# A change to a kernel

A Trainium2 kernel in raw Bass. Each change is traced through the code before it is run; then its result is given, and at the end why.

## The inputs

From the reference program:

~~~python
kernel_name = 'mk_perceiver_d2_seqx_r4_f9bd15'
~~~

The reference program's inputs, by name, type and shape:

~~~text
x: float32 [16, 64, 256]
ctx_1024: float32 [16, 256, 256]
L0_xattn_Wv: float32 [256, 256]
L0_xattn_Wk: float32 [256, 256]
L0_xattn_Wq: float32 [256, 256]
L0_xattn_Wo: float32 [256, 256]
L0_xattn_bo: float32 [256]
L0_attn_Wq: float32 [256, 256]
L0_attn_Wk: float32 [256, 256]
L0_attn_Wv: float32 [256, 256]
L0_attn_Wgamma: float32 [256, 16]
L0_attn_Wf1: float32 [256, 16]
L0_attn_Wf2: float32 [16, 256]
L0_attn_Wog1: float32 [256, 16]
L0_attn_Wog2: float32 [16, 256]
L0_attn_norm_w: float32 [256]
L0_attn_Wo: float32 [256, 256]
L0_ffn_wq: float32 [256, 256]
L0_ffn_bq: float32 [256]
L0_ffn_wk: float32 [256, 256]
L0_ffn_bk: float32 [256]
L0_ffn_wv: float32 [256, 256]
L0_ffn_bv: float32 [256]
L0_ffn_wo: float32 [256, 256]
L0_ffn_bo: float32 [256]
L0_ffn_ln1_g: float32 [256]
L0_ffn_ln1_b: float32 [256]
L0_ffn_ln2_g: float32 [256]
L0_ffn_ln2_b: float32 [256]
L0_ffn_wr: float32 [256, 8]
L0_ffn_w1: float32 [8, 256, 1024]
L0_ffn_b1: float32 [8, 1024]
L0_ffn_w2: float32 [8, 1024, 256]
L0_ffn_b2: float32 [8, 256]
L1_xattn_w_proj: float32 [256, 256]
L1_xattn_b_proj: float32 [256]
L1_attn_W_DQ: float32 [256, 64]
L1_attn_W_UQ: float32 [64, 256]
L1_attn_W_QR: float32 [64, 128]
L1_attn_W_DKV: float32 [256, 64]
L1_attn_W_UK: float32 [64, 256]
L1_attn_W_UV: float32 [64, 256]
L1_attn_W_KR: float32 [256, 8]
L1_attn_W_O: float32 [256, 256]
L1_ffn_W_base: float32 [256, 256]
L1_ffn_b_base: float32 [256]
L1_ffn_W_enc: float32 [8, 256, 64]
L1_ffn_b_enc: float32 [8, 64]
L1_ffn_W_dec: float32 [8, 64, 256]
L1_ffn_b_dec: float32 [8, 256]
L1_ffn_W_down: float32 [8, 256, 64]
L1_ffn_b_down: float32 [8, 64]
L1_ffn_W_up: float32 [8, 64, 256]
L1_ffn_b_up: float32 [8, 256]
L1_ffn_connected_idx: int32 [8]
~~~

## The kernel

This version passes the check below. Parts that the changes do not touch are left out, as marked.

~~~python
from contextlib import ExitStack
import concourse.bass as bass
from concourse import mybir
ALU = mybir.AluOpType
ACT = mybir.ActivationFunctionType
F32 = mybir.dt.float32
BF16 = mybir.dt.bfloat16
I32 = mybir.dt.int32
U32 = mybir.dt.uint32
AX = mybir.AxisListType
P = 128
B = 16
T = 64
S = 256
D = 256
H = 16
HD = D // H
KD = D // P
TOK = B * T
NT = TOK // P
HH = H // KD
VA = HD + 1
EPS = 1e-5
ONE = 1
# ... lines 25 to 31 left out
        self.nc, self.stage, self.stack, self.sems = nc, stage, ExitStack(), []
# ... lines 33 to 38 left out
    def sb(self, name, shape, dtype=F32):
        return self.stack.enter_context(self.nc.sbuf_tensor(f"{self.stage}_{name}", shape, dtype))
    def ps(self, name, shape, dtype=F32):
        return self.stack.enter_context(self.nc.psum_tensor(f"{self.stage}_{name}", shape, dtype))
    def sem(self, name):
        self.sems.append(Scope.pool.pop(0))
        return self.sems[-1]
# ... lines 46 to 56 left out
        for sem in ended:
# ... lines 58 to 64 left out
    for sem in Scope.pool:
        nc.gpsimd.sem_inc(sem, ONE)
class Steps:
    def __init__(self, eng, sem, start=0):
        self.eng, self.sem, self.start, self.n = eng, sem, start, 0
# ... lines 70 to 73 left out
def norm_stage(nc, stage, src, ident, eps, xnT=None, gain=None, shift=None, keep=None, product=None, heads_out=None, add_to=None):
    with Scope(nc, stage) as sc:
# ... lines 76 to 85 left out
        with sc.block() as block:
            @block.vector
            def _(dve):
# ... lines 89 to 96 left out
                with dve.Fori(0, NT // 2) as two:
                    t = 2 * two
                    def take_product(j):
# ... lines 100 to 103 left out
                        else:
                            for b in range(2):
                                for e in range(2):
                                    ins = nc.vector.tensor_copy(heads_out[e * T:(e + 1) * T, bass.ds(2 * t + 2 * j + b, 1), :, e * HD:(e + 1) * HD],
# ... lines 108 to 132 left out
            def _(pe):
                with pe.Fori(0, NT // 2) as two:
# ... lines 135 to 141 left out
                    if product is not None:
                        weights, bias, ones = product
# ... lines 144 to 152 left out
            def _(act):
                act.wait_ge(var_done, ONE + NT)
                nc.scalar.activation(std[:, :], meanvar[:, :, 1], ACT.Sqrt, bias=eps[:, 0:1]).then_inc(std_done, 1)
                with act.Fori(0, NT // 2) as two:
                    t = 2 * two
                    for j in range(2):
# ... lines 159 to 163 left out
                        if gain is None:
                            ins = nc.scalar.activation(xnt[:, j, :, :], xnt_ps[j][:, :, :], ACT.Copy)
                        else:
                            for k in range(KD):
                                ins = nc.scalar.activation(xnt[:, j, k, :], xnt_ps[j][:, k, :], ACT.Identity, scale=gain[:, k:k + 1], bias=shift[:, k:k + 1] if shift is not None else 0.0)
                        ins.then_inc(xnt_ready, 1)
def project_stage(nc, stage, jobs):
    N = 512
    with Scope(nc, stage) as sc:
        RING = 4
# ... lines 174 to 176 left out
        with sc.block() as block:
# ... lines 178 to 186 left out
            def _(act):
                for n, ((parts, outs), cols) in enumerate(work):
                    act.wait_ge(acc_mm, ONE + n + 1)
                    for out, func, bias in outs:
                        ins = nc.scalar.activation(out[:, cols], acc[n % RING][0:out.shape[0], :], func, **({} if bias is None else {"bias": bias}))
# ... lines 192 to 194 left out
def recurrence_inputs_stage(nc, stage, r, same_head, gate):
    N = 512
# ... lines 197 to 233 left out
def recurrence_stage(nc, stage, r, same_head, head_of, diag, history, spare):
    U = 8
    V = 4
    TURNS = T // U
    with Scope(nc, stage) as sc:
# ... lines 239 to 244 left out
        o_ps = sc.ps("o_ps", [P, 8, HH, U])
        par_ps = [sc.ps(f"par_ps{i}", [P, 2 * KD, B, U]) for i in range(2)]
        update = sc.ps("update", [P, KD, B, HD])
        cleared, par_ready, v_ready, o_mm, o_taken = (sc.sem(n) for n in ("cleared", "par_ready", "v_ready", "o_mm", "o_taken"))
        t_ready, faded_ready, u_mm, upd_ready, state_ready, q_ready = ([sc.sem(f"{n}{m}") for m in range(KD)] for n in (
# ... lines 250 to 252 left out
        with sc.block() as block:
# ... lines 254 to 285 left out
            def _(pool):
# ... lines 287 to 290 left out
                def query(t, m):
# ... lines 292 to 294 left out
                    nc.gpsimd.tensor_tensor(q_in[t % 2][m][:, :, :], state[t % 2][m][:, :, :], row("q", t, m), ALU.mult).then_inc(q_ready[m], 1)
# ... lines 296 to 304 left out
            def _(pe):
                def values(t, m):
                    pe.wait_ge(v_ready, ONE + HD * (t // V + 1))
# ... lines 308 to 313 left out
                def output(t, m):
                    pe.wait_ge(q_ready[m], ONE + t + 1)
# ... lines 316 to 337 left out
            def _(act):
# ... lines 339 to 343 left out
                def value_rows(n):
# ... lines 345 to 348 left out
                    for i in range(HD):
                        nc.scalar.activation(v_in[n % 4][:, :, :, :, i].rearrange("p t m b -> p (m b) t"), v, ACT.Copy, scale=diag[:, i:i + 1]).then_inc(v_ready, 1)
# ... lines 351 to 353 left out
                for turn in range(TURNS):
# ... lines 355 to 359 left out
                    nc.scalar.activation(history[:, :, :, U * turn:U * turn + U], o_ps[:, 0:4, :, :], ACT.Copy).then_inc(o_taken, 1)
def regroup_stage(nc, stage, history, ident, gate, gated):
    with Scope(nc, stage) as sc:
        h_ps = [sc.ps(f"h_ps{i}", [T, 4, B // 2, HD]) for i in range(4)]
        h_mm, h_taken = sc.sem("h_mm"), sc.sem("h_taken")
        work = [(m, bh, h4) for m in range(KD) for bh in range(2) for h4 in range(2)]
        with sc.block() as block:
# ... lines 367 to 375 left out
            def _(dve):
                for n, (m, bh, h4) in enumerate(work):
                    dve.wait_ge(h_mm, ONE + n + 1)
                    cols = slice(m * P + h4 * 4 * HD, m * P + (h4 + 1) * 4 * HD)
                    for j in range(2):
                        rows = slice(j * T, (j + 1) * T)
                        tiles = slice(bh * 4, bh * 4 + 4)
                        ins = nc.vector.tensor_tensor(gated[rows, tiles, cols].rearrange("p t (h d) -> p t h d", h=4),
                                                      h_ps[n % 4][:, :, j::2, :].rearrange("p h b d -> p b h d"),
                                                      gate[rows, tiles, cols].rearrange("p t (h d) -> p t h d", h=4), ALU.mult)
                    ins.then_inc(h_taken, 1)
def load_stage(nc, stage, tiles, d, loaded):
    with Scope(nc, stage) as sc:
        with sc.block() as block:
            @block.sync
            def _(sp):
                for name, tile in tiles.items():
                    src = d[name]
                    if len(tile.shape) == 3 and len(src.shape) == 2:
                        src = src.rearrange("(k p) n -> p k n", p=P)
                    sp.dma_start(tile[tuple(slice(None) for _ in tile.shape)], src).then_inc(loaded, 16)
                sp.wait_ge(loaded, ONE + 16 * len(tiles))
def fill_stage(nc, stage, tile, value):
    with Scope(nc, stage) as sc:
        filled = sc.sem("filled")
        with sc.block() as block:
# ... lines 402 to 408 stand in the diff
        ctxT = [sc.sb(f"ctxT{j}", [P, KD, S]) for j in range(NB)]
        ctx = None if projected else [sc.sb(f"ctx{j}", [P, 2, D]) for j in range(NB)]
        keysT = [sc.sb(f"keysT{j}", [P, KD, S]) for j in range(2)] if projected else ctxT
        vals = [sc.sb(f"vals{j}", [P, 2, 2, 8, 32]) for j in range(2)]
        qpair = [sc.sb(f"qpair{j}", [P, KD, 2, 2, T]) for j in range(2)]
# ... lines 414 to 430 stand in the diff
        def transposed(n, r):
# ... lines 432 to 446 stand in the diff
            return w_ps[place[what] % 3]
        with sc.block() as block:
            @block.sync
            def _(sp):
                for n in range(B):
                    if n >= NB:
                        if projected:
                            sp.wait_ge(v_mm, ONE + n - NB + 1)
                        else:
                            sp.wait_ge(v_ready, ONE + 2 * (n - NB + 1))
                            sp.wait_ge(s_mm, ONE + 4 * (n - NB + 1))
                    sp.dma_start(ctxT[n % NB][:, :, :], ctxT_d[n].rearrange("(k p) s -> p k s", p=P)).then_inc(ctx_in[n % NB], 16)
                    if ctx is not None:
                        sp.dma_start(ctx[n % NB][:, :, :], ctx_d[n].rearrange("(k p) s -> p k s", p=P)).then_inc(ctx_in[n % NB], 16)
            @block.gpsimd
            def _(pool):
                def queries(t):
                    if t >= 2:
                        pool.wait_ge(s_mm, ONE + 4 * (2 * t - 2))
                    for e in range(2):
                        nc.gpsimd.tensor_scalar(qpair[t % 2][:, :, :, e, :], QT[:, :, t * P:(t + 1) * P].rearrange("p m (j q) -> p m j q", j=2), par_q[:, e:e + 1], None, ALU.mult).then_inc(q_ready, 1)
                def take_values(n):
                    pool.wait_ge(*loaded(n))
                    if n >= 2:
# ... lines 471 to 476 stand in the diff
                pool.wait_ge(zeroed, ONE + 2)
                if not projected:
                    take_values(0)
                for n in range(B):
                    if n % 2 == 0 and n // 2 + 1 < NT:
# ... lines 482 to 487 stand in the diff
                    u = place[what]
# ... lines 489 to 501 stand in the diff
                            mm = nc.tensor.matmul(acc[:, c * D:(c + 1) * D], ctxT[n % NB][:, k, c * P:(c + 1) * P], WvT[:, k, :], start=(k == 0), stop=(k == KD - 1))
                    mm.then_inc(v_mm, 1)
                def scores(n):
                    t, j = n // 2, n % 2
                    pe.wait_ge(q_ready, ONE + 2 * t + 2)
                    if projected:
                        pe.wait_ge(k_ready, ONE + n + 1)
                    else:
                        pe.wait_ge(*loaded(n))
                    if n >= 1:
                        pe.wait_ge(exp_done, ONE + 4 * n)
                    keys = keysT[n % len(keysT)]
                    for m in range(KD):
                        for r in range(4):
                            rows = slice(32 * r, 32 * r + 32)
                            mm = nc.tensor.matmul(s_ps[r][:, m, :], qpair[t % 2][rows, m, j, :, :], keys[rows, m, :], start=True, stop=True)
                            if m == KD - 1:
                                mm.then_inc(s_mm, 1)
                def transposes(n, r):
                    acc = work_bank((n, r))
                    pe.wait_ge(exp_done, ONE + 4 * n + r + 1)
                    for m in range(KD):
                        for c in range(2):
                            mm = nc.tensor.transpose(acc[:, (2 * m + c) * P:(2 * m + c + 1) * P], prob[n % 2][:, r, m, c * P:(c + 1) * P], ident[:, :])
                    mm.then_inc(pt_mm, 1)
                def values(n):
                    t, j = n // 2, n % 2
                    pe.wait_ge(v_ready, ONE + 2 * n + 2)
                    if j == 0 and t >= 1:
                        pe.wait_ge(heads_ready, ONE + t)
# ... lines 532 to 543 stand in the diff
                    acc = work_bank(("out", t))
# ... lines 545 to 564 stand in the diff
                def take_keys(n):
                    act.wait_ge(k_mm, ONE + n + 1)
                    if n >= 2:
                        act.wait_ge(s_mm, ONE + 4 * (n - 1))
                    nc.scalar.activation(keysT[n % 2][:, :, :], bank(("k", n))[:, :].rearrange("p (m s) -> p m s", m=KD), ACT.Copy).then_inc(k_ready, 1)
# ... lines 570 to 576 stand in the diff
                        nc.scalar.activation(vals[n % 2][:, e, :, :, e * HD:(e + 1) * HD].rearrange("p c i d -> p (c i) d"),
                                             bank(("v", n))[:, :].rearrange("p (i e d) -> p i e d", e=2, d=HD)[:, :, e, :], ACT.Copy).then_inc(v_ready, 1)
                def exps(n, r):
                    act.wait_ge(max_ready, ONE + 4 * n + r + 1)
# ... lines 581 to 607 stand in the diff
                    dve.wait_ge(s_mm, ONE + 4 * n + r + 1)
                    if n >= 2:
                        dve.wait_ge(exp_done, ONE + 4 * (n - 2) + r + 1)
                    nc.vector.tensor_reduce(negmax[n % 2][:, r, :], s_ps[r][:, :, :], AX.X, ALU.max, negate=True).then_inc(max_ready, 1)
                def take_transposed(n, r):
                    dve.wait_ge(pt_mm, ONE + 4 * n + r + 1)
# ... lines 614 to 640 stand in the diff
    single = limit is not None
    G = 4 if single else KD
    with Scope(nc, stage) as sc:
        top = sc.sb("top", [P, 4, 8])
        den = [sc.sb(f"den{j}", [P, 4, 8]) for j in range(2)]
        rden = [sc.sb(f"rden{j}", [P, 4, 8]) for j in range(2)]
        shifted = [sc.sb(f"shifted{r}", [P, 8, T]) for r in range(4)]
        prob = [sc.sb(f"prob{j}", [P, 16, 2, T]) for j in range(2)]
        probT = [sc.sb(f"probT{j}", [P, 16, P]) for j in range(2)]
        headsT = sc.sb("headsT", [P, 2, KD, P])
        s_ps = [sc.ps(f"s_ps{r}", [P, 8, T]) for r in range(4)]
        pt_ps = [sc.ps(f"pt_ps{i}", [P, 4, P]) for i in range(2)]
        o_ps = sc.ps("o_ps", [P, 2, KD, P])
        out_ps = sc.ps("out_ps", [P, 2, D])
        (s_mm, top_ready, shifted_ready, exp_done, den_ready, rden_ready, p_ready, pt_mm, pt_ready, pv_mm, heads_ready, out_mm, x_added) = (sc.sem(n) for n in (
            "s_mm", "top_ready", "shifted_ready", "exp_done", "den_ready", "rden_ready", "p_ready", "pt_mm", "pt_ready", "pv_mm", "heads_ready", "out_mm", "x_added"))
# ... lines 657 to 664 left out
        with sc.block() as block:
            @block.tensor
            def _(pe):
                def scores(u):
                    if u >= 1:
                        pe.wait_ge(shifted_ready, ONE + 4 * u)
                    for i in range(2):
                        for g in range(G):
                            for j in range(2):
                                b = 4 * u + 2 * i + j
                                for r in range(4):
                                    rows = slice(32 * r, 32 * r + 32)
# ... lines 677 to 681 left out
                                    if i == 1 and g == G - 1 and j == 1:
                                        mm.then_inc(s_mm, 1)
                def transposes(u, n):
                    pe.wait_ge(p_ready, ONE + 4 * u + (2 * (n // 2) + 2 if single else n + 1))
                    if 4 * u + n >= 2:
                        pe.wait_ge(pt_ready, ONE + 4 * u + n - 1)
                    for i in range(4):
                        mm = nc.tensor.transpose(pt_ps[n % 2][:, i, :], prob[u % 2][:, 4 * n + i, :, :], ident[:, :])
                    mm.then_inc(pt_mm, 1)
                def values(u):
                    pe.wait_ge(pt_ready, ONE + 4 * u + 4)
                    if u >= 1:
                        pe.wait_ge(heads_ready, ONE + u)
# ... lines 695 to 702 left out
                    mm.then_inc(pv_mm, 1)
                def output(u):
                    pe.wait_ge(heads_ready, ONE + u + 1)
                    if u >= 1:
                        pe.wait_ge(x_added, ONE + u)
# ... lines 708 to 712 left out
                    mm.then_inc(out_mm, 1)
# ... lines 714 to 724 left out
            def _(pool):
                for u in range(NU):
                    for r in range(4):
                        pool.wait_ge(rden_ready, ONE + 4 * u + r + 1)
                        nc.gpsimd.tensor_tensor(of_bank(u, r), of_bank(u, r), rden[u % 2][:, r, :].unsqueeze(2).to_broadcast([P, 8, T]), ALU.mult).then_inc(p_ready, 1)
            @block.scalar
            def _(act):
                def exps(u, r):
                    act.wait_ge(shifted_ready, ONE + 4 * u + r + 1)
                    if u >= 2:
                        act.wait_ge(pt_mm, ONE + 4 * (u - 1))
                    nc.scalar.activation(of_bank(u, r), shifted[r][:, :, :], ACT.Exp, scale=scale).then_inc(exp_done, 1)
                def take_transposed(u, n):
                    act.wait_ge(pt_mm, ONE + 4 * u + n + 1)
                    if u >= 2:
                        act.wait_ge(pv_mm, ONE + u - 1)
                    nc.scalar.activation(probT[u % 2][:, 4 * n:4 * n + 4, :], pt_ps[n % 2][:, :, :], ACT.Copy).then_inc(pt_ready, 1)
                def take_heads(u):
                    act.wait_ge(pv_mm, ONE + u + 1)
                    if u >= 1:
                        act.wait_ge(out_mm, ONE + u)
                    nc.scalar.activation(headsT[:, :, :, :], o_ps[:, :, :, :], ACT.Copy).then_inc(heads_ready, 1)
# ... lines 747 to 759 left out
            def _(dve):
                def maxima(u, r):
                    dve.wait_ge(s_mm, ONE + 4 * u + r + 1)
                    nc.vector.tensor_reduce(top[:, r, :], s_ps[r][:, :, :], AX.X, ALU.max).then_inc(top_ready, 1)
# ... lines 764 to 777 left out
                def reciprocals(u, r):
                    dve.wait_ge(den_ready, ONE + 4 * u + r + 1)
                    if u >= 2:
                        dve.wait_ge(p_ready, ONE + 4 * (u - 2) + r + 1)
                    nc.vector.reciprocal(rden[u % 2][:, r, :], den[u % 2][:, r, :]).then_inc(rden_ready, 1)
                def add(u):
                    dve.wait_ge(out_mm, ONE + u + 1)
                    nc.vector.tensor_tensor(X[:, 2 * u:2 * u + 2, :], out_ps[:, :, :], X[:, 2 * u:2 * u + 2, :], ALU.add).then_inc(x_added, 1)
# ... lines 786 to 802 left out
def queries_keys_stage(nc, stage, xnT, wq, bq, wk, bk, par, QT, keys):
    N = 512
    work = [(m, c) for m in range(KD) for c in range(TOK // N)]
    with Scope(nc, stage) as sc:
        q_ps = [sc.ps(f"q_ps{i}", [P, N]) for i in range(4)]
        k_ps = [sc.ps(f"k_ps{i}", [P, N]) for i in range(4)]
        q_mm, k_mm, q_ready, k_ready = (sc.sem(n) for n in ("q_mm", "k_mm", "q_ready", "k_ready"))
# ... lines 810 to 829 left out
E = 8
# ... lines 831 to 834 left out
def routing_stage(nc, stage, hT, wr, upto, all_ones, expert_ids, slot, slot_kept, weight):
    with Scope(nc, stage) as sc:
# ... lines 837 to 854 left out
        with sc.block() as block:
# ... lines 856 to 874 left out
            def _(dve):
# ... lines 876 to 878 left out
                for t in range(NT):
                    ins = nc.vector.max(best[:, t, :], logits[:, t, :])
                step.link(ins)
                for t in range(NT):
                    ins = nc.vector.max_index(best_id[:, t, :], best[:, t, :], logits[:, t, :])
# ... lines 884 to 927 left out
def experts_stage(nc, stage, w1_d, w2_d, buf_d, y_d, w1, w2, w_in, b1, b2, ones, gain, shift, ident):
    with Scope(nc, stage) as sc:
        rows = [sc.sb(f"rows{j}", [P, 2, D]) for j in range(2)]
# ... lines 931 to 940 left out
        with sc.block() as block:
# ... lines 942 to 991 left out
            def _(act):
                with act.Fori(0, E // 2) as two:
                    for j in range(2):
                        act.wait_ge(xt_mm, ONE + 2 * two + j + 1)
                        act.wait_ge(h_mm, ONE + NH * 2 * two)
                        for k in range(KD):
                            ins = nc.scalar.activation(rowsT[j][:, k, :], xt_ps[j][:, k, :], ACT.Identity, scale=gain[:, k:k + 1], bias=shift[:, k:k + 1])
# ... lines 999 to 1005 left out
            def _(dve):
                with dve.Fori(0, E // 2) as two:
                    for j in range(2):
                        dve.wait_ge(y_mm, ONE + 2 * two)
                        for i in range(NH):
                            dve.wait_ge(h_mm, ONE + NH * (2 * two + j) + i + 1)
                            for f in range(2):
                                ins = nc.vector.tensor_scalar(hidden[j][:, 2 * i + f, :], h_ps[i][:, f, :], b1[:, bass.ds(2 * two + j, 1), 2 * i + f], 0.0, ALU.add, ALU.max)
# ... lines 1014 to 1017 left out
def combine_stage(nc, stage, X, Y, y_d, slot, weight):
    RING = 4
# ... lines 1020 to 1102 left out
R = 64
N2 = NA // 2
def losses_stage(nc, stage, xnT, encT, w_dec, b_dec, loss):
    N = 512
    work = [(n, m, c) for n2 in range(N2) for m in range(KD) for c in range(TOK // N) for n in (2 * n2, 2 * n2 + 1)]
    RING = 4
    with Scope(nc, stage) as sc:
# ... lines 1110 to 1113 left out
        with sc.block() as block:
            @block.tensor
            def _(pe):
                for i, (n, m, c) in enumerate(work):
                    if i >= RING:
                        pe.wait_ge(diff_ready, ONE + i - RING + 1)
                    rows = slice(n % 2 * R, (n % 2 + 1) * R)
                    nc.tensor.matmul(r_ps[i % RING][:, :], w_dec[rows, n // 2, m * P:(m + 1) * P], encT[rows, n // 2, c * N:(c + 1) * N], start=True, stop=True).then_inc(r_mm, 1)
            @block.vector
            def _(dve):
                def total(i):
# ... lines 1125 to 1127 left out
                    nc.vector.tensor_reduce(loss[:, n, m, bs], square[i % RING][:, :].rearrange("p (b t) -> p b t", t=T), AX.X, ALU.add).then_inc(sum_ready, 1)
                for i, (n, m, c) in enumerate(work):
# ... lines 1130 to 1132 left out
                    nc.vector.scalar_tensor_tensor(diff[i % RING][:, :], r_ps[i % RING][:, :], b_dec[:, m, n:n + 1], xnT[:, m, c * N:(c + 1) * N], ALU.add, ALU.subtract).then_inc(diff_ready, 1)
# ... lines 1134 to 1144 left out
def choose_stage(nc, stage, loss, ones, adapter_ids, connected, b_up, b_base, pick, pick_rows, bias):
    with Scope(nc, stage) as sc:
# ... lines 1147 to 1152 left out
        l_mm, dve_step = sc.sem("l_mm"), sc.sem("dve_step")
# ... lines 1154 to 1157 left out
        with sc.block() as block:
            @block.tensor
            def _(pe):
                nc.tensor.matmul(l_ps[:, :, :, :], ones[:, :], loss[:, :, :, :], start=True, stop=True).then_inc(l_mm, 1)
            @block.vector
            def _(dve):
# ... lines 1164 to 1180 left out
                for i in range(2):
                    rows = slice(i * R, (i + 1) * R)
# ... lines 1183 to 1187 left out
def adapted_stage(nc, stage, X, xnT, midT, pick_rows, bias, w_base, w_up, ident, outT, out_d):
    N = 512
    work = [(m, c) for c in range(TOK // N) for m in range(KD)]
    with Scope(nc, stage) as sc:
        o_ps = [sc.ps(f"o_ps{i}", [P, N]) for i in range(len(work))]
        picked, o_mm, o_ready, stored = (sc.sem(n) for n in ("picked", "o_mm", "o_ready", "stored"))
        with sc.block() as block:
            @block.gpsimd
            def _(pool):
                for j in range(N2):
                    mid = midT[:, j, :].rearrange("p (b t) -> p b t", b=B)
                    nc.gpsimd.tensor_tensor(mid, mid, pick_rows[:, j, :].unsqueeze(2).to_broadcast([P, B, T]), ALU.mult).then_inc(picked, 1)
# ... lines 1200 to 1216 left out
            def _(dve):
                for i, (m, c) in enumerate(work):
                    dve.wait_ge(o_mm, ONE + i + 1)
                    bs = slice(c * (N // T), (c + 1) * (N // T))
                    nc.vector.tensor_tensor(outT[:, m, c * N:(c + 1) * N].rearrange("p (b t) -> p b t", t=T), o_ps[i][:, :].rearrange("p (b t) -> p b t", t=T),
                                            bias[:, m, bs].unsqueeze(2).to_broadcast([P, N // T, T]), ALU.add).then_inc(o_ready, 1)
            @block.sync
            def _(sp):
                for i, (m, c) in enumerate(work):
                    sp.wait_ge(o_ready, ONE + i + 1)
                    sp.dma_start(out_d[m * P:(m + 1) * P, c * N:(c + 1) * N], outT[:, m, c * N:(c + 1) * N]).then_inc(stored, 16)
                sp.wait_ge(stored, ONE + 16 * len(work))
def model(nc, d, out):
    with Scope(nc, "all") as sc:
# ... lines 1231 to 1237 stand in the diff
        QT = sc.sb("QT", [P, KD, TOK])
        C_WoT = sc.sb("C_WoT", [P, KD, D])
        C_bo = sc.sb("C_bo", [1, D])
        expert_ids = sc.sb("expert_ids", [P, E])
        l0 = sc.stack.enter_context(Scope(nc, "l0"))
        names = ["A_WkT", "A_WvT", "A_WqT", "A_WoT", "R_Wq", "R_Wk", "R_Wv", "R_Wg", "R_Wo", "R_Wf1", "R_Wog1", "B_Wq", "B_Wk", "B_Wv", "B_Wo", "B_wr"]
        W = {n: l0.sb(n, [P, KD, d[n].shape[1]]) for n in names}
        rows = {n: l0.sb(n, list(d[n].shape)) for n in ["A_bo", "R_Wf2", "R_Wog2", "R_gain", "same_head", "head_of", "diag", "B_g1", "B_s1", "B_g2", "B_s2", "B_bq", "B_bk", "B_bv", "B_bo", "B_b2"]}
        upto = l0.sb("upto", [P, P], BF16)
        all_ones = l0.sb("all_ones", [P, P], BF16)
        b1 = l0.sb("b1", [P, E, KF])
        w1 = [l0.sb(f"w1_{j}", [P, KD, FF]) for j in range(2)]
        w2 = [l0.sb(f"w2_{j}", [P, KF, D]) for j in range(2)]
        w_in = [sc.stack.enter_context(nc.semaphore(f"w_in{j}")) for j in range(2)]
        loaded, cst = (sc.stack.enter_context(nc.semaphore(n)) for n in ("loaded", "cst"))
        start_semaphores(nc, sc.stack)
        with sc.block() as block:
# ... lines 1255 to 1261 stand in the diff
                    n += 16
                for j in range(2):
                    sp.dma_start(w1[j][:, :, :], d["B_w1"][j].rearrange("(k p) f -> p k f", p=P)).then_inc(w_in[j], 16)
                    sp.dma_start(w2[j][:, :, :], d["B_w2"][j].rearrange("(k p) f -> p k f", p=P)).then_inc(w_in[j], 16)
                sp.wait_ge(loaded, n)
            @block.vector
            def _(dve):
                nc.vector.memset(eps[:, :], EPS).then_inc(cst, 1)
                nc.vector.memset(ones[:, :], 1.0).then_inc(cst, 1)
                nc.vector.memset(all_ones[:, :], 1.0).then_inc(cst, 1)
        def dump(X=X):
            stored = sc.sem("stored")
            with sc.block() as block:
                @block.sync
                def _(sp):
                    sp.dma_start(out.rearrange("(t p) d -> p t d", p=P), X[:, :, :]).then_inc(stored, 16)
# ... lines 1278 to 1284 stand in the diff
            r = {n: rs.sb(n, [P, KD, TOK]) for n in ("q", "q_sig", "k", "k_sig", "v", "f", "gamma", "a")}
            low_f = rs.sb("low_f", [HD, TOK])
            low_g = rs.sb("low_g", [HD, TOK])
            gate = rs.sb("gate", [P, NT, D])
            history = r["q_sig"].rearrange("p m (a t) -> p (m a) t", t=T).rearrange("p (c h) t -> p c h t", c=4)
            gated = r["k_sig"].rearrange("p m (t d) -> p (m t) d", d=D)
            norm_stage(nc, "n1", X, ident, eps, xnT)
            project_stage(nc, "p1", [([(W[w][:, k, :], xnT[:, k, :]) for k in range(KD)], [(low[:, :], ACT.Copy, None)]) for w, low in (("R_Wf1", low_f), ("R_Wog1", low_g))])
            project_stage(nc, "p2",
                          half_jobs(W["R_Wq"], xnT, lambda m: [(r["q"][:, m, :], ACT.Copy, None), (r["q_sig"][:, m, :], ACT.Sigmoid, None)])
                          + half_jobs(W["R_Wk"], xnT, lambda m: [(r["k"][:, m, :], ACT.Copy, None), (r["k_sig"][:, m, :], ACT.Sigmoid, None)])
                          + half_jobs(W["R_Wv"], xnT, lambda m: [(r["v"][:, m, :], ACT.Copy, None)])
                          + half_jobs(W["R_Wg"], xnT, lambda m: [(r["gamma"][:, m, :], ACT.Sigmoid, None)])
                          + [([(rows["R_Wf2"][:, m * P:(m + 1) * P], low_f)], [(r["f"][:, m, :], ACT.Sigmoid, None)]) for m in range(KD)])
            token_product_stage(nc, "p3", low_g, rows["R_Wog2"][:, :], gate, ACT.Sigmoid)
            recurrence_inputs_stage(nc, "p4", r, rows["same_head"], gate)
# ... lines 1301 to 1305 left out
        with Scope(nc, "ffn") as fs:
            Y = fs.sb("Y", [P, NT, D])
            keys = fs.sb("keys", [P, KD, B, 2, T])
            vals = fs.sb("vals", [P, B, HH, 2 * HD])
# ... lines 1310 to 1313 left out
            batch_attention_stage(nc, "a1", Y, QT, keys, vals, ident, W["B_Wo"], rows["B_bo"], ones)
# ... lines 1315 to 1323 left out
            norm_stage(nc, "n6", Y, ident, eps, xnT=xnT, gain=rows["B_g2"], shift=rows["B_s2"], keep=xn)
            routing_stage(nc, "m1", xnT, W["B_wr"], upto, all_ones, expert_ids, slot, slot_kept, weight)
            scatter_stage(nc, "m2", xn, slot_kept, zeros, buf_d)
            experts_stage(nc, "m3", d["B_w1"], d["B_w2"], buf_d, y_d, w1, w2, w_in, b1, rows["B_b2"], ones, rows["B_g2"], rows["B_s2"], ident)
            combine_stage(nc, "m4", X, Y, y_d, slot, weight)
        if STOP == 3:
# ... lines 1330 to 1336 stand in the diff
            def weight(name, shape):
                return ms.sb(name, shape)
            small = {n: ms.sb(n, shape) for n, shape in dict(D_low=[P, KD, P], D_KR=[P, KD, 2 * P], D_UQ=[P, 2 * G4 * P], D_UK=[P, G4 * P], D_UV=[P, D], D_WO=[P, KD, D],
                                                              D_cos=[P, T], D_sin=[P, T], D_limit=[P, T]).items()}
            w_loaded = ms.sem("loaded")
            lowT = ms.sb("lowT", [P, TOK])
            Q, Q_swap, K = (ms.sb(n, [P, G4, TOK]) for n in ("Q", "Q_swap", "K"))
            KR, KR_swap = (ms.sb(n, [P, TOK]) for n in ("KR", "KR_swap"))
            vals = ms.sb("vals", [P, B, HH, 2 * HD])
            load_stage(nc, "l8", small, d, w_loaded)
            fill_stage(nc, "f8", vals[:, :, :, :], 0.0)
            norm_stage(nc, "n8", X, ident, eps, xnT=xnT)
            project_stage(nc, "p8", half_jobs(small["D_low"], xnT, lambda m: [(lowT[:, :], ACT.Copy, None)])
                          + half_jobs(small["D_KR"], xnT, lambda m: [((KR, KR_swap)[m][:, :], ACT.Copy, None)]))
# ... lines 1351 to 1357 left out
        with Scope(nc, "ada") as fs:
# ... lines 1359 to 1362 left out
            w_loaded = fs.sem("loaded")
# ... lines 1364 to 1367 left out
            bias = fs.sb("bias", [P, KD, B])
            outT = fs.sb("outT", [P, KD, TOK])
            load_stage(nc, "l12", small, d, w_loaded)
            norm_stage(nc, "n12", X, ident, eps, xnT=xnT)
            project_stage(nc, "p12", half_jobs(small["F_enc"], xnT, lambda j: [(encT[:, j, :], ACT.Relu, small["F_benc"][:, j:j + 1])])
                          + half_jobs(small["F_down"], xnT, lambda j: [(midT[:, j, :], ACT.Relu, small["F_bdown"][:, j:j + 1])]))
            losses_stage(nc, "p13", xnT, encT, small["F_dec"], small["F_bdec"], loss)
            choose_stage(nc, "p14", loss, ones, expert_ids, connected, small["F_bup"], small["F_bbase"], pick, pick_rows, bias)
            adapted_stage(nc, "p15", X, xnT, midT, pick_rows, bias, small["F_base"], small["F_up"], ident, outT, out)
STOP = 6
def kernel(**inputs):
    import numpy as np
    import concourse.bacc as bacc
    from concourse.bass_utils import run_bass_kernel_spmd
    f = {k: np.asarray(v) for k, v in inputs.items()}
    p = np.arange(P)
    a = {
        "x": f["x"].reshape(TOK, D),
# ... lines 1386 to 1392 stand in the diff
        "diag": (p[:, None] % HD == np.arange(HD)).astype(np.float32),
        "R_Wq": f["L0_attn_Wq"], "R_Wk": f["L0_attn_Wk"], "R_Wv": f["L0_attn_Wv"], "R_Wg": np.repeat(f["L0_attn_Wgamma"], HD, axis=1), "R_Wo": f["L0_attn_Wo"],
        "R_Wf1": f["L0_attn_Wf1"], "R_Wog1": f["L0_attn_Wog1"], "R_Wf2": f["L0_attn_Wf2"], "R_Wog2": f["L0_attn_Wog2"],
        "upto": np.triu(np.ones((P, P))).astype("bfloat16"), "expert_ids": np.tile(np.arange(E, dtype=np.float32), (P, 1)),
        "B_wr": f["L0_ffn_wr"], "B_w1": f["L0_ffn_w1"], "B_w2": f["L0_ffn_w2"], "B_b2": f["L0_ffn_b2"].reshape(1, E, D),
# ... lines 1398 to 1402 left out
        "C_WoT": f["L1_xattn_w_proj"].T, "C_bo": f["L1_xattn_b_proj"].reshape(1, D),
    }
    def slots(w, lo):
        out = np.zeros((w.shape[0], H, 32), np.float32)
# ... lines 1407 to 1410 left out
    HR = HD // 2
# ... lines 1412 to 1418 left out
    sin[HD:HD + HR] = np.repeat(np.sin(angle), 2, axis=0) * np.tile([[-1.0], [1.0]], (HR // 2, 1))
    a |= {
# ... lines 1421 to 1425 left out
        "D_cos": np.tile(cos, (4, 1)), "D_sin": np.tile(sin, (4, 1)),
        "D_limit": np.tile(np.where(np.tri(T) > 0, 80.0, -1000.0).astype(np.float32), (2, 1)),
# ... lines 1428 to 1443 left out
~~~

## The check

Each version is built for the chip and then run in the instruction-level simulator with its race detector on. The run must end, and the outputs must be finite and agree with the reference within bounds. A version can fail by a data race, a semaphore race, a deadlock, NaN or inf, wrong values, a read of memory that it has not written, or a refusal by the build. The simulator fills memory that was never written with NaN and refuses most reads of bytes that still belong to an earlier tile.

## Change 1, to the kernel above

~~~diff
--- before.py
+++ after.py
@@ -402,7 +402,7 @@
             @block.gpsimd
             def _(pool):
                 nc.gpsimd.memset(tile, value).then_inc(filled, 1)
-def context_attention_stage(nc, stage, X, QT, par_q, own, ident, ctxT_d, ctx_d, WkT, WvT, WoT, bo, ones):
+def context_attention_stage(nc, stage, X, QT, par_q, half, twice, ident, ctxT_d, ctx_d, WkT, WvT, WoT, bo, ones):
     NB = 3
     projected = WkT is not None
     with Scope(nc, stage) as sc:
@@ -414,17 +414,20 @@
         negmax = [sc.sb(f"negmax{j}", [P, 4, KD]) for j in range(2)]
         prob = [sc.sb(f"prob{j}", [P, 4, KD, S]) for j in range(2)]
         probT = [sc.sb(f"probT{j}", [P, 4, KD, 2, P]) for j in range(2)]
-        rden = sc.sb("rden", [P, 2 * KD, T])
+        den = [sc.sb(f"den{j}", [P, KD, 4]) for j in range(2)]
+        rden = [sc.sb(f"rden{j}", [P, KD, 4]) for j in range(2)]
+        spread = [sc.sb(f"spread{j}", [P, KD, 4, 2 * HD]) for j in range(2)]
+        factor = sc.sb("factor", [P, 2 * KD, T])
         headsT = sc.sb("headsT", [P, 2 * KD, T])
         s_ps = [sc.ps(f"s_ps{r}", [P, KD, S]) for r in range(4)]
         w_ps = [sc.ps(f"w_ps{i}", [P, 512]) for i in range(3)]
         o_ps = sc.ps("o_ps", [P, 2, 2 * KD, T])
         ctx_in = [sc.sem(f"ctx_in{j}") for j in range(NB)]
-        (zeroed, k_mm, k_ready, v_mm, v_ready, q_ready, s_mm, max_ready, exp_done, pt_mm, pt_dve, pt_act, pv_mm, rden_ready, heads_ready, out_mm, x_added) = (sc.sem(n) for n in (
+        (zeroed, k_mm, k_ready, v_mm, v_ready, q_ready, s_mm, max_ready, exp_done, pt_mm, pt_dve, pt_act, pv_mm, rden_ready, spread_ready, factor_ready, heads_ready, out_mm, x_added) = (sc.sem(n) for n in (
             "zeroed", "k_mm", "k_ready", "v_mm", "v_ready", "q_ready", "s_mm", "max_ready", "exp_done", "pt_mm", "pt_dve", "pt_act", "pv_mm",
-            "rden_ready", "heads_ready", "out_mm", "x_added"))
+            "rden_ready", "spread_ready", "factor_ready", "heads_ready", "out_mm", "x_added"))
         loads = 16 if projected else 32
-        on_act = (3,) if projected else (1, 3)
+        on_act = (3,)
         on_dve = tuple(r for r in range(4) if r not in on_act)
         def loaded(n):
             return ctx_in[n % NB], ONE + loads * (n // NB + 1)
@@ -432,15 +435,15 @@
             done, mine = (pt_act, on_act) if r in on_act else (pt_dve, on_dve)
             return done, ONE + len(mine) * n + mine.index(r) + 1
         uses = []
-        for n in range(-1, B):
-            if projected and n + 1 < B:
-                uses += [(("k", n + 1), (k_ready, ONE + n + 2)), (("v", n + 1), (v_ready, ONE + 2 * n + 4))]
-            if n < 0:
-                continue
+        def projections(n):
+            return [(("k", n), (k_ready, ONE + n + 1)), (("v", n), (v_ready, ONE + 2 * n + 2))] if projected and n < B else []
+        uses += projections(0) + projections(1)
+        for n in range(B):
             for r in range(4):
+                uses.append(((n, r), transposed(n, r)))
                 if r == 1 and n % 2 == 0 and n > 0:
                     uses.append((("out", n // 2 - 1), (x_added, ONE + n // 2)))
-                uses.append(((n, r), transposed(n, r)))
+            uses += projections(n + 2)
         uses.append((("out", NT - 1), (x_added, ONE + NT)))
         place = {what: u for u, (what, _) in enumerate(uses)}
         def bank(what):
@@ -471,6 +474,12 @@
                         pool.wait_ge(pv_mm, ONE + n - 1)
                     for e in range(2):
                         nc.gpsimd.tensor_copy(vals[n % 2][:, e, :, :, e * HD:(e + 1) * HD], ctx[n % NB][:, :, :].rearrange("p c (i e d) -> p c i e d", e=2, d=HD)[:, :, :, e, :]).then_inc(v_ready, 1)
+                def spread_out(n):
+                    pool.wait_ge(rden_ready, ONE + n + 1)
+                    if n >= 2:
+                        pool.wait_ge(pv_mm, ONE + n - 1)
+                    nc.gpsimd.tensor_tensor(spread[n % 2][:, :, :, :].rearrange("p m r d -> p (m r) d"), rden[n % 2][:, :, :].rearrange("p m r -> p (m r)").unsqueeze(2).to_broadcast([P, 4 * KD, 2 * HD]),
+                                            half[:, :].unsqueeze(1).to_broadcast([P, 4 * KD, 2 * HD]), ALU.mult).then_inc(spread_ready, 1)
                 queries(0)
                 for j in range(2):
                     nc.gpsimd.memset(vals[j][:, :, :, :, :], 0.0).then_inc(zeroed, 1)
@@ -482,6 +491,7 @@
                         queries(n // 2 + 1)
                     if not projected and n + 1 < B:
                         take_values(n + 1)
+                    spread_out(n)
             @block.tensor
             def _(pe):
                 def work_bank(what):
@@ -489,13 +499,14 @@
                     if u >= 3:
                         pe.wait_ge(*uses[u - 3][1])
                     return w_ps[u % 3]
-                def project(n):
+                def keys_of(n):
                     pe.wait_ge(*loaded(n))
                     acc = work_bank(("k", n))
                     for m in range(KD):
                         for k in range(KD):
                             mm = nc.tensor.matmul(acc[:, m * S:(m + 1) * S], WkT[:, k, m * P:(m + 1) * P], ctxT[n % NB][:, k, :], start=(k == 0), stop=(k == KD - 1))
                     mm.then_inc(k_mm, 1)
+                def values_of(n):
                     acc = work_bank(("v", n))
                     for c in range(2):
                         for k in range(KD):
@@ -532,12 +543,14 @@
                     for r in (2, 3):
                         pe.wait_ge(*transposed(n, r))
                     for m in range(KD):
-                        for what in range(2):
-                            for e in range(2):
-                                for c in range(2):
-                                    for r in range(4):
-                                        mm = nc.tensor.matmul(o_ps[32 * r:32 * r + 32, what, 2 * m + j, :], own[:, e, :] if what else vals[n % 2][:, e, c, 4 * m + r, :],
-                                                              probT[n % 2][:, r, m, c, e * T:(e + 1) * T], start=(e == c == 0), stop=(e == c == 1))
+                        for e in range(2):
+                            for c in range(2):
+                                for r in range(4):
+                                    nc.tensor.matmul(o_ps[32 * r:32 * r + 32, 0, 2 * m + j, :], vals[n % 2][:, e, c, 4 * m + r, :],
+                                                     probT[n % 2][:, r, m, c, e * T:(e + 1) * T], start=(e == c == 0), stop=(e == c == 1))
+                    pe.wait_ge(spread_ready, ONE + n + 1)
+                    for m in range(KD):
+                        mm = nc.tensor.matmul(o_ps[:, 1, 2 * m + j, :], spread[n % 2][:, m, :, :], twice[:, :], start=True, stop=True)
                     mm.then_inc(pv_mm, 1)
                 def output(t):
                     pe.wait_ge(heads_ready, ONE + t + 1)
@@ -545,20 +558,22 @@
                     for k in range(KD):
                         nc.tensor.matmul(acc[:, 0:D], headsT[:, 2 * k:2 * k + 2, :], WoT[:, k, :], start=(k == 0), stop=False)
                     nc.tensor.matmul(acc[:, 0:D], ones[0:1, :], bo[0:1, :], start=False, stop=True).then_inc(out_mm, 1)
-                if projected:
-                    project(0)
+                for n in range(2 if projected else 0):
+                    keys_of(n)
+                    values_of(n)
                 scores(0)
                 for n in range(B):
-                    if projected and n + 1 < B:
-                        project(n + 1)
-                    for r in range(3):
+                    for r in range(4):
+                        transposes(n, r)
                         if r == 1 and n % 2 == 0 and n > 0:
                             output(n // 2 - 1)
-                        transposes(n, r)
                     if n + 1 < B:
                         scores(n + 1)
-                    transposes(n, 3)
+                    if projected and n + 2 < B:
+                        keys_of(n + 2)
                     values(n)
+                    if projected and n + 2 < B:
+                        values_of(n + 2)
                 output(NT - 1)
             @block.scalar
             def _(act):
@@ -570,7 +585,7 @@
                 def take_values(n):
                     act.wait_ge(v_mm, ONE + n + 1)
                     if n < 2:
-                        act.wait_ge(zeroed, ONE + n + 1)
+                        act.wait_ge(zeroed, ONE + 2)
                     else:
                         act.wait_ge(pv_mm, ONE + n - 1)
                     for e in range(2):
@@ -581,27 +596,31 @@
                     if n >= 2:
                         act.wait_ge(pt_mm, ONE + 4 * (n - 2) + r + 1)
                     for m in range(KD):
-                        ins = nc.scalar.activation(prob[n % 2][:, r, m, :], s_ps[r][:, m, :], ACT.Exp, bias=negmax[n % 2][:, r, m:m + 1])
+                        ins = nc.scalar.activation(prob[n % 2][:, r, m, :], s_ps[r][:, m, :], ACT.Exp, bias=negmax[n % 2][:, r, m:m + 1], accum_out=den[n % 2][:, m, r:r + 1])
                     ins.then_inc(exp_done, 1)
                 def take_transposed(n, r):
                     act.wait_ge(pt_mm, ONE + 4 * n + r + 1)
                     if n >= 2:
                         act.wait_ge(pv_mm, ONE + n - 1)
                     nc.scalar.activation(probT[n % 2][:, r, :, :, :], bank((n, r))[:, :].rearrange("p (m c q) -> p m c q", m=KD, c=2), ACT.Copy).then_inc(pt_act, 1)
-                if projected:
-                    take_keys(0)
-                    take_values(0)
+                for n in range(2 if projected else 0):
+                    take_keys(n)
+                    take_values(n)
+                for r in range(4):
+                    exps(0, r)
                 for n in range(B):
-                    exps(n, 0)
-                    exps(n, 1)
-                    if projected and n + 1 < B:
-                        take_keys(n + 1)
-                    exps(n, 2)
-                    if projected and n + 1 < B:
-                        take_values(n + 1)
-                    exps(n, 3)
                     for r in on_act:
                         take_transposed(n, r)
+                    if n + 1 < B:
+                        exps(n + 1, 0)
+                        exps(n + 1, 1)
+                    if projected and n + 2 < B:
+                        take_keys(n + 2)
+                    if n + 1 < B:
+                        exps(n + 1, 2)
+                        exps(n + 1, 3)
+                    if projected and n + 2 < B:
+                        take_values(n + 2)
             @block.vector
             def _(dve):
                 def maxima(n, r):
@@ -614,27 +633,36 @@
                     if n >= 2:
                         dve.wait_ge(pv_mm, ONE + n - 1)
                     nc.vector.tensor_copy(probT[n % 2][:, r, :, :, :], bank((n, r))[:, :].rearrange("p (m c q) -> p m c q", m=KD, c=2)).then_inc(pt_dve, 1)
+                def reciprocals(n):
+                    dve.wait_ge(exp_done, ONE + 4 * n + 4)
+                    if n >= 2:
+                        dve.wait_ge(spread_ready, ONE + n - 1)
+                    nc.vector.reciprocal(rden[n % 2][:, :, :], den[n % 2][:, :, :]).then_inc(rden_ready, 1)
                 def heads(t):
                     dve.wait_ge(pv_mm, ONE + 2 * t + 2)
-                    nc.vector.reciprocal(rden[:, :, :], o_ps[:, 1, :, :]).then_inc(rden_ready, 1)
-                    dve.wait_ge(rden_ready, ONE + t + 1)
+                    nc.vector.tensor_copy(factor[:, :, :], o_ps[:, 1, :, :]).then_inc(factor_ready, 1)
+                    dve.wait_ge(factor_ready, ONE + t + 1)
                     if t >= 1:
                         dve.wait_ge(out_mm, ONE + t)
-                    nc.vector.tensor_tensor(headsT[:, :, :], o_ps[:, 0, :, :], rden[:, :, :], ALU.mult).then_inc(heads_ready, 1)
+                    nc.vector.tensor_tensor(headsT[:, :, :], o_ps[:, 0, :, :], factor[:, :, :], ALU.mult).then_inc(heads_ready, 1)
                 def add(t):
                     dve.wait_ge(out_mm, ONE + t + 1)
                     nc.vector.tensor_tensor(X[:, t, :], bank(("out", t))[:, 0:D], X[:, t, :], ALU.add).then_inc(x_added, 1)
+                for r in range(4):
+                    maxima(0, r)
                 for n in range(B):
                     for r in range(4):
-                        maxima(n, r)
-                    if n % 2 == 0 and n > 0:
-                        heads(n // 2 - 1)
-                    for r in range(4):
-                        if r == 1 and n % 2 == 0 and n > 0:
-                            add(n // 2 - 1)
+                        if r == 3:
+                            reciprocals(n)
                         if r not in on_act:
                             take_transposed(n, r)
-                heads(NT - 1)
+                        if r == 2 and n % 2 == 0 and n > 0:
+                            add(n // 2 - 1)
+                    if n + 1 < B:
+                        for r in range(4):
+                            maxima(n + 1, r)
+                    if n % 2 == 1:
+                        heads(n // 2)
                 add(NT - 1)
 def batch_attention_stage(nc, stage, X, QT, KT, vblk, ident, WoT, bo, ones, limit=None, scale=1.0):
     NU = NT // 2
@@ -1231,7 +1259,8 @@
         X = sc.sb("X", [P, NT, D])
         ident = sc.sb("ident", [P, P])
         par4, par16 = (sc.sb(n, [P, 2]) for n in ("par4", "par16"))
-        own = sc.sb("own", [P, 2, 2 * HD])
+        twice = sc.sb("twice", [P, T])
+        half = sc.sb("half", [P, 2 * HD])
         eps = sc.sb("eps", [P, 1])
         ones = sc.sb("ones", [P, P])
         xnT = sc.sb("xnT", [P, KD, TOK])
@@ -1255,7 +1284,7 @@
             @block.sync
             def _(sp):
                 n = 0
-                for dst, src in [(X[:, :, :], d["x"].rearrange("(t p) d -> p t d", p=P)), (ident[:, :], d["ident"]), (par4[:, :], d["par4"]), (par16[:, :], d["par16"]), (own[:, :, :], d["own"]), (C_bo[:, :], d["C_bo"]), (C_WoT[:, :, :], d["C_WoT"].rearrange("(k p) n -> p k n", p=P)), (upto[:, :], d["upto"]), (expert_ids[:, :], d["expert_ids"]),
+                for dst, src in [(X[:, :, :], d["x"].rearrange("(t p) d -> p t d", p=P)), (ident[:, :], d["ident"]), (par4[:, :], d["par4"]), (par16[:, :], d["par16"]), (twice[:, :], d["twice"]), (half[:, :], d["half"]), (C_bo[:, :], d["C_bo"]), (C_WoT[:, :, :], d["C_WoT"].rearrange("(k p) n -> p k n", p=P)), (upto[:, :], d["upto"]), (expert_ids[:, :], d["expert_ids"]),
                                  (b1[:, :, :], d["B_b1"].rearrange("p (e f) -> p e f", e=E))] \
                         + [(W[k][:, :, :], d[k].rearrange("(k p) n -> p k n", p=P)) for k in names] + [(rows[k][:, :], d[k]) for k in rows]:
                     sp.dma_start(dst, src).then_inc(loaded, 16)
@@ -1278,7 +1307,7 @@
                     sp.wait_ge(stored, ONE + 16)
         norm_stage(nc, "n0", X, ident, eps, xnT)
         project_stage(nc, "q0", half_jobs(W["A_WqT"], xnT, lambda m: [(QT[:, m, :], ACT.Copy, None)]))
-        context_attention_stage(nc, "a0", X, QT, par16, own, ident, d["ctxT"], None, W["A_WkT"], W["A_WvT"], W["A_WoT"], rows["A_bo"], ones)
+        context_attention_stage(nc, "a0", X, QT, par16, half, twice, ident, d["ctxT"], None, W["A_WkT"], W["A_WvT"], W["A_WoT"], rows["A_bo"], ones)
         if STOP == 1:
             return dump()
         with Scope(nc, "rec") as rs:
@@ -1330,7 +1359,7 @@
             return dump()
         l0.stack.close()
         norm_stage(nc, "n7", X, ident, eps, xnT=xnT)
-        context_attention_stage(nc, "a2", X, xnT, par4, own, ident, d["ctxT"], d["ctx"], None, None, C_WoT, C_bo, ones)
+        context_attention_stage(nc, "a2", X, xnT, par4, half, twice, ident, d["ctxT"], d["ctx"], None, None, C_WoT, C_bo, ones)
         if STOP == 4:
             return dump()
         with Scope(nc, "mla") as ms:
@@ -1386,7 +1415,7 @@
         "ctxT": f["ctx_1024"].transpose(0, 2, 1),
         "ident": np.eye(P, dtype=np.float32),
         **{name: (p[:, None] // HD % 2 == np.arange(2)).astype(np.float32) / over for name, over in (("par4", 4), ("par16", 16))},
-        "own": np.tile((np.arange(2)[:, None] == np.arange(2 * HD) // HD).astype(np.float32), (P, 1, 1)),
+        "twice": np.tile(np.eye(T, dtype=np.float32), (2, 1)), "half": (p[:, None] // T == np.arange(2 * HD) // HD).astype(np.float32),
         "A_WqT": f["L0_xattn_Wq"].T, "A_WkT": f["L0_xattn_Wk"].T, "A_WvT": f["L0_xattn_Wv"].T, "A_WoT": f["L0_xattn_Wo"].T,
         "A_bo": f["L0_xattn_bo"].reshape(1, D),
         "same_head": (p[:, None] // HD == p // HD).astype(np.float32), "head_of": (p[:, None] // HD == np.arange(HH)).astype(np.float32),
~~~

### Trace

1. The hunks, in order.
- Signature: `own` gives way to `half, twice`.
- Buffers: `rden` becomes two [P,2,4] tiles. `den` x2, `spread` x2 and `factor` are added. New semaphores are `spread_ready` and `factor_ready`. `on_act` becomes `(3,)` in both modes.
- `uses`: two projections lead, `out` follows `(n,1)`, and the projections of n+2 close each trip.
- Pool: `spread_out`, one call per n.
- PE: `project` is split in two, `values` takes its denominators from `spread` and `twice`, and the main loop is reordered.
- ACT: `zeroed` wait of 2, `accum_out=den`, and exps run one trip ahead.
- DVE: `reciprocals`, `heads` with `factor`, and maxima run one trip ahead.
- Model and host: `twice` [P,64] and `half` [P,32] are declared, loaded, passed and built.

2. Do names reach their bytes? `twice` and `half` are `sc.sb` tiles, both stand in the `loaded` list with `d["twice"]` and `d["half"]`, and SP waits for the whole count. Host shapes are [128,64] and [128,32], float32. Both calls pass `half, twice` in signature order. Whether `own` survives in an omitted line is not shown.

3. Is the arithmetic right? Scores use `qpair[rows, m, j, :, :]` as stationary, so s_ps partitions are (e,q), 2x64. Hence `den[(e,q), m, r]` is the sum of the exponentials for head (m,r,e). `half[p,d]` is 1 where p//64 == d//16, so `spread[(e,q), m, r, (e',d)]` is the reciprocal where e = e' and 0 elsewhere. The matmul with `twice` sums p with p%64 == q', which gives output row 32r+16e'+d, column q' = rden of (e',q'). The numerator writes `o_ps[32r:32r+32, 0, 2m+j, :]` with the e block in columns e*HD, so the rows agree. `heads` multiplies slot 0 by `factor`, where it formerly multiplied by the reciprocal of the summed denominator.

4. Is PSUM accumulation safe? o_ps is 2*4*64 = 512 fp32, one bank. The Trainium skill's PSUM page says a starting matmul clears the written bits of the whole bank on its quadrants. For m=0 quadrant r gets (e,c) = 00, 01, 10, 11 before m=1 starts there, so each sum is complete when its bits are cleared. The `twice` matmuls start and stop alone, after both m. Data of j=0 is not erased by j=1. No group is open when another starts in its quadrant.

5. Do the PE order and `uses` agree? Projected: k0,v0,k1,v1,(0,0)..(0,3),k2,v2,(1,0)... PE issues keys_of(0), values_of(0), keys_of(1), values_of(1), transposes 0..3, keys_of(2), values_of(2). At n=2: (2,0),(2,1),out0,(2,2),(2,3),k4,v4, and the PE loop does `transposes(n, r)` and then `output` at r==1. At n=14 and 15 `projections` returns an empty list, as the PE condition `n + 2 < B` does. `out7` comes last. Order identical, so bank indices hold.

6. Can the bank waits form a cycle? v1 (u=3) needs k_ready 1, which ACT supplies first. At n=2, (2,2) waits for (2,0) and (2,3) for (2,1), both DVE copies. k4 waits for out0, meaning `x_added` from `add(0)`, which DVE runs after take_transposed(2,2); (2,2) is ahead of k4 on PE. v4 waits for (2,2), (3,0) for (2,3) on ACT, (3,1) for k4 and (3,2) for v4. ACT takes k4 after exps(3,1), which need scores(3), already ahead of keys_of(4). take_values(4) needs v_mm 5 and pv_mm 3, both before (3,2) on PE. Unprojected, (3,0) waits for out0. Every wait points backwards.

7. Does the new loop spread -> values close on itself? values(n) waits `spread_ready` n+1. Pool's spread_out(n) needs rden_ready n+1. DVE's reciprocals(n), after take_transposed(n,2), needs exp_done 4n+4, and ACT issued those exps before take_transposed(n,3). Pool's items before spread_out(n) are queries (s_mm 4n, scores up to n-1) and unprojected take_values(n+1) (pv_mm n, so values(n-1)). Both precede. heads(0), at the end of DVE trip 1, needs pv_mm 2; output(0) and values(2) need heads_ready 1 in PE trip 2. heads(1) needs out_mm 1 from trip 2. The tail heads(7), output(7), add(7) ends the chain.

8. Is `den` overwritten while being read? exps(2,r) writes den[0], last read by reciprocals(0). exps(2,r) waits max_ready, maxima(2,r) waits s_mm, scores(2) is in PE trip 1, and PE passed `spread_ready` ONE+1 in values(0) before that. That wait implies reciprocals(0) finished, so the order is transitive, for every n. The two accumulators of an r go to different columns. The Trainium skill's ScalarE queue is strict FIFO, so the count on the m=1 instruction covers m=0.

9. Other reuse. rden[n%2]: reciprocals(n) waits spread_ready n-1, covering spread_out(n-2). spread[n%2]: Pool waits pv_mm n-1, covering values(n-2). factor: the copy of heads(t) waits pv_mm 2t+2, and values(2t) waited heads_ready t, so the former multiply is done; its own read waits factor_ready t+1. headsT waits out_mm t. o_ps at j=0 waits heads_ready t, and heads_ready is raised by the second of the two DVE reads.

10. keysT and vals one trip further ahead: take_keys(n+2) waits s_mm 4(n+1), scores up to n done. take_values(n+2) waits pv_mm n+1, values(n) done. Loading n+3 over ctxT waits v_mm n+1, values_of(n) done, and keys_of(n) precedes it. The unprojected SP waits cover the `take_values` reads and scores. probT: with DVE taking 0, 1, 2, `for r in (2, 3)` covers all four, since DVE counts in order.

11. Bank collisions: s_ps[r] is read by DVE, then ACT behind max_ready, then rewritten after exp_done 4(n+1). Work banks pass through `uses`. The total of 4+3+1 = 8 banks is unchanged.

12. Operand legality: Pool's `tensor_tensor` reads SBUF only, shapes [P,8,32] throughout. `heads` has one PSUM input. The stationary `spread` slice is 4*32 = 128 columns, moving 64. SBUF growth is about 2.3 KiB. The stage takes two more semaphores; the size of `Scope.pool` stands in omitted lines.

13. Weighing: no fault was found. The riskiest access is the `accum_out` write of den by an ACT that runs one trip ahead, closed by `pe.wait_ge(spread_ready, ONE + n + 1)` ahead of later scores. What remains open is the unseen semaphore pool and the builder's handling of the accumulator output. The forecast is a pass.

Verdict before the run: it passes the check (chance of passing: 83 in 100).

### Result

The version passed the check. It also gave the right result on a Trainium2 chip.

## Why change 1 passed

A near version failed with a data race:

~~~text
RaceCondition: Serialization hazard (Pool instruction with Q7 core 4 reading SBUF partitions 64-79 then Pool instruction with Q7 core 0 reading SBUF partitions 64-79): the earlier instruction is Pool instruction #21 and engine Pool is only synchronized with Pool instructions through #19 when the current instruction issues; two Q7 cores both reading, or both writing, the same 16 SBUF partitions at the same time can corrupt data and hang the Pool engine (seen on trn2 hardware). Make the Pool engine wait for the earlier instruction's completion before it issues the current one.
Earlier instruction:
[cut]
~~~

From that version to this one (the hunks that bear on the fault; 10 others are left out):

~~~diff
--- before.py
+++ after.py
@@ -479,13 +479,10 @@
                     if n >= 2:
                         pool.wait_ge(pv_mm, ONE + n - 1)
-                    for e in range(2):
-                        rows = slice(e * T, e * T + T)
-                        nc.gpsimd.tensor_copy(spread[n % 2][rows, :, :, e * HD:(e + 1) * HD].rearrange("p m r d -> p r m d"),
-                                              rden[n % 2][rows, :, :].unsqueeze(3).to_broadcast([T, 4, KD, HD])).then_inc(spread_ready, 1)
+                    nc.gpsimd.tensor_tensor(spread[n % 2][:, :, :, :].rearrange("p m r d -> p (m r) d"), rden[n % 2][:, :, :].rearrange("p m r -> p (m r)").unsqueeze(2).to_broadcast([P, 4 * KD, 2 * HD]),
+                                            half[:, :].unsqueeze(1).to_broadcast([P, 4 * KD, 2 * HD]), ALU.mult).then_inc(spread_ready, 1)
                 queries(0)
                 for j in range(2):
                     nc.gpsimd.memset(vals[j][:, :, :, :, :], 0.0).then_inc(zeroed, 1)
-                    nc.gpsimd.memset(spread[j][:, :, :, :], 0.0).then_inc(zeroed, 1)
-                pool.wait_ge(zeroed, ONE + 4)
+                pool.wait_ge(zeroed, ONE + 2)
                 if not projected:
                     take_values(0)
@@ -1418,5 +1416,5 @@
         "ident": np.eye(P, dtype=np.float32),
         **{name: (p[:, None] // HD % 2 == np.arange(2)).astype(np.float32) / over for name, over in (("par4", 4), ("par16", 16))},
-        "twice": np.tile(np.eye(T, dtype=np.float32), (2, 1)),
+        "twice": np.tile(np.eye(T, dtype=np.float32), (2, 1)), "half": (p[:, None] // T == np.arange(2 * HD) // HD).astype(np.float32),
         "A_WqT": f["L0_xattn_Wq"].T, "A_WkT": f["L0_xattn_Wk"].T, "A_WvT": f["L0_xattn_Wv"].T, "A_WoT": f["L0_xattn_Wo"].T,
         "A_bo": f["L0_xattn_bo"].reshape(1, D),
~~~

The place that could most easily break is the new Pool work in `spread_out`, which must put each half's reciprocals into its own 16 columns.

The near version did it with two copies over `rows = slice(e * T, e * T + T)`. With e = 1 the operands start at partition 64. Pool cores are counted from the operand's start partition, so core 0 reads partitions 64-79 there. In an instruction that starts at partition 0, core 4 reads them. The message names exactly that pair: "Q7 core 4 reading SBUF partitions 64-79 then Pool instruction with Q7 core 0 reading SBUF partitions 64-79", with Pool synchronized "only" through #19 when #21 was the earlier instruction. Instruction #21 is likely a `queries` `tensor_scalar` over all 128 partitions; the e = 0 copy covers only partitions 0-63.

The passing version uses one `tensor_tensor` over `spread[n % 2][:, :, :, :]`, `rden[n % 2][:, :, :]` and `half[:, :]`. Every printed Pool compute operand in this stage then starts at partition 0, so a given 16 partitions always belong to the same core. The zeros in `half` fill the other half's columns, so the `spread` memsets and their `zeroed` counts go too.

The deciding rule comes from the message; the Trainium skill adds that consecutive Pool instructions are no barrier between cores.

The trace in hindsight. The forecast was right. Steps 6 to 9 decided it: the recounted waits point backwards, and `pe.wait_ge(spread_ready, ONE + n + 1)` does protect `den`. Step 3 correctly shows that `half` separates the two halves.

The trace missed the risk that the near version hit. Step 12 tests the Pool `tensor_tensor` for memory and shape only, and never asks which core serves which partitions or where the operands start.

Steps 2 and 12 left the survival of `own` and the size of `Scope.pool` to omitted lines, and step 13 left the accumulator output open. The pass settles these for the build and the simulator, and the chip run gave the right result.

To carry over. When a change adds Pool compute on part of the partitions, compare its operands' start partitions with those of the neighbouring Pool instructions; different starts give the same 16 partitions to different cores, and a completion wait is then needed between them.
